# Last phase (shared expert, expert combine and gate): per-tile residual loads and stores, weights split ahead, deeper gather ring

A Trainium2 kernel in raw Bass, reviewed for correctness before it was run.

## The reference

~~~python
import numpy as np
import jax
import jax.numpy as jnp
def _softmax(x, axis=-1):
    return jax.nn.softmax(x, axis=axis)
def _gelu(x):
    return jax.nn.gelu(x, approximate=True)
def _silu(x):
    return jax.nn.silu(x)
def _sigmoid(x):
    return jax.nn.sigmoid(x)
def _layernorm(x, axis=-1, eps=1e-05):
    m = jnp.mean(x, axis=axis, keepdims=True)
    v = jnp.var(x, axis=axis, keepdims=True)
    return (x - m) / jnp.sqrt(v + eps)
def _scatter_add(tgt, idx, src, axis=0):
    return tgt.at[idx].add(src)
def _segment_sum(src, seg, n):
    return jax.ops.segment_sum(src, seg, n)
kernel_name = 'mk_recurrent_d2_jaxref_r8_6437e5'
def setup_inputs(seed: int=0):
    np.random.seed(seed)
    _w = jnp.asarray
    def _L0_attn_setup():
        import math
        import jax, jax.numpy as jnp
        import numpy as np
        HID = 256
        H = 16
        HKV = 8
        D = HID // H
        F = D
        SEQ = 256
        BATCH = 2
        THETA = 10000.0
        def _rotate_half(x):
            x1, x2 = (x[..., :x.shape[-1] // 2], x[..., x.shape[-1] // 2:])
            return jnp.concatenate((-x2, x1), axis=-1)
        def _softmax_kernel(x, R):
            n = jnp.sqrt(jnp.sum(x * x, axis=-1, keepdims=True))
            x = x / jnp.maximum(n, 1e-06)
            p = jnp.einsum('...d,ed->...e', x, R)
            feats = jnp.concatenate([jnp.sin(p), jnp.cos(p)], axis=-1)
            return feats / math.sqrt(F)
        key = jax.random.key(seed)
        ks = jax.random.split(key, 10)
        s = lambda k, shape, scale=0.02: jax.random.normal(k, shape, dtype=jnp.float32) * scale
        return {'hidden_states': jax.random.normal(ks[0], (BATCH, SEQ, HID), dtype=jnp.float32), 'Wq': s(ks[1], (HID, HID)), 'bq': s(ks[2], (HID,)), 'Wk': s(ks[3], (HKV * D, HID)), 'bk': s(ks[4], (HKV * D,)), 'Wv': s(ks[5], (HKV * D, HID)), 'bv': s(ks[6], (HKV * D,)), 'Wo': s(ks[7], (HID, HID)), 'bo': s(ks[8], (HID,)), 'rand_matrix': jax.random.normal(ks[9], (F // 2, D), dtype=jnp.float32)}
    _L0_attn_in = _L0_attn_setup()
    def _L0_ffn_setup():
        import jax, jax.numpy as jnp
        import numpy as np
        from functools import partial
        SEQ, BATCH, HIDDEN = (256, 4, 256)
        FFN = 176
        N_EXPERTS = 8
        TOP_K = 2
        EPS = 1e-20
        key = jax.random.key(seed)
        k0, k1, k2, k3 = jax.random.split(key, 4)
        x = jax.random.normal(k0, (SEQ, BATCH, HIDDEN), dtype=jnp.float32)
        wg = jax.random.normal(k1, (N_EXPERTS, HIDDEN), dtype=jnp.float32) * 0.02
        w1 = jax.random.normal(k2, (N_EXPERTS, HIDDEN, 2 * FFN), dtype=jnp.float32) * 0.02
        w2 = jax.random.normal(k3, (N_EXPERTS, FFN, HIDDEN), dtype=jnp.float32) * 0.02
        return {'x': x, 'wg': wg, 'w1': w1, 'w2': w2}
    _L0_ffn_in = _L0_ffn_setup()
    def _L1_attn_setup():
        import jax, jax.numpy as jnp
        import numpy as np
        N_HEADS = 16
        key = jax.random.key(seed)
        ks = jax.random.split(key, 9)
        B, S, D = (2, 256, 256)
        s = 0.02
        return {'X': jax.random.normal(ks[0], (B, S, D), jnp.float32), 'Wq': jax.random.normal(ks[1], (D, D), jnp.float32) * s, 'bq': jax.random.normal(ks[2], (D,), jnp.float32) * s, 'Wk': jax.random.normal(ks[3], (D, D), jnp.float32) * s, 'bk': jax.random.normal(ks[4], (D,), jnp.float32) * s, 'Wv': jax.random.normal(ks[5], (D, D), jnp.float32) * s, 'bv': jax.random.normal(ks[6], (D,), jnp.float32) * s, 'Wo': jax.random.normal(ks[7], (D, D), jnp.float32) * s, 'bo': jax.random.normal(ks[8], (D,), jnp.float32) * s}
    _L1_attn_in = _L1_attn_setup()
    def _L1_ffn_setup():
        import jax, jax.numpy as jnp
        import numpy as np
        B, S, H = (4, 128, 256)
        E, K, I, SI = (16, 4, 176, 704)
        def _silu_mul(gu, inter):
            return jax.nn.silu(gu[:, :inter]) * gu[:, inter:]
        key = jax.random.key(seed)
        ks = jax.random.split(key, 7)
        s = 0.02
        return {'hidden_states': jax.random.normal(ks[0], (B, S, H), jnp.float32), 'gate_w': jax.random.normal(ks[1], (E, H), jnp.float32) * s, 'expert_gate_up': jax.random.normal(ks[2], (E, 2 * I, H), jnp.float32) * s, 'expert_down': jax.random.normal(ks[3], (E, H, I), jnp.float32) * s, 'shared_gate_up': jax.random.normal(ks[4], (2 * SI, H), jnp.float32) * s, 'shared_down': jax.random.normal(ks[5], (H, SI), jnp.float32) * s, 'shared_gate_vec': jax.random.normal(ks[6], (1, H), jnp.float32) * s}
    _L1_ffn_in = _L1_ffn_setup()
    _d = {'L0_attn_hidden_states': _L0_attn_in['hidden_states'], 'L0_attn_Wq': _L0_attn_in['Wq'], 'L0_attn_bq': _L0_attn_in['bq'], 'L0_attn_Wk': _L0_attn_in['Wk'], 'L0_attn_bk': _L0_attn_in['bk'], 'L0_attn_Wv': _L0_attn_in['Wv'], 'L0_attn_bv': _L0_attn_in['bv'], 'L0_attn_Wo': _L0_attn_in['Wo'], 'L0_attn_bo': _L0_attn_in['bo'], 'L0_attn_rand_matrix': _L0_attn_in['rand_matrix'], 'L0_ffn_wg': _L0_ffn_in['wg'], 'L0_ffn_w1': _L0_ffn_in['w1'], 'L0_ffn_w2': _L0_ffn_in['w2'], 'L1_attn_Wq': _L1_attn_in['Wq'], 'L1_attn_bq': _L1_attn_in['bq'], 'L1_attn_Wk': _L1_attn_in['Wk'], 'L1_attn_bk': _L1_attn_in['bk'], 'L1_attn_Wv': _L1_attn_in['Wv'], 'L1_attn_bv': _L1_attn_in['bv'], 'L1_attn_Wo': _L1_attn_in['Wo'], 'L1_attn_bo': _L1_attn_in['bo'], 'L1_ffn_gate_w': _L1_ffn_in['gate_w'], 'L1_ffn_expert_gate_up': _L1_ffn_in['expert_gate_up'], 'L1_ffn_expert_down': _L1_ffn_in['expert_down'], 'L1_ffn_shared_gate_up': _L1_ffn_in['shared_gate_up'], 'L1_ffn_shared_down': _L1_ffn_in['shared_down'], 'L1_ffn_shared_gate_vec': _L1_ffn_in['shared_gate_vec']}
    _x0 = _d['L0_attn_hidden_states']
    _d['L0_attn_hidden_states'] = jax.random.normal(jax.random.fold_in(jax.random.key(seed), 1), (4, 1024, 256), dtype=_x0.dtype)
    del _x0
    return _d
def reference(L0_attn_hidden_states, L0_attn_Wq, L0_attn_bq, L0_attn_Wk, L0_attn_bk, L0_attn_Wv, L0_attn_bv, L0_attn_Wo, L0_attn_bo, L0_attn_rand_matrix, L0_ffn_wg, L0_ffn_w1, L0_ffn_w2, L1_attn_Wq, L1_attn_bq, L1_attn_Wk, L1_attn_bk, L1_attn_Wv, L1_attn_bv, L1_attn_Wo, L1_attn_bo, L1_ffn_gate_w, L1_ffn_expert_gate_up, L1_ffn_expert_down, L1_ffn_shared_gate_up, L1_ffn_shared_down, L1_ffn_shared_gate_vec):
    def _L0_attn_ref(hidden_states, Wq, bq, Wk, bk, Wv, bv, Wo, bo, rand_matrix):
        import math
        import jax, jax.numpy as jnp
        import numpy as np
        HID = 256
        H = 16
        HKV = 8
        D = HID // H
        F = D
        SEQ = 256
        BATCH = 2
        THETA = 10000.0
        def _rotate_half(x):
            x1, x2 = (x[..., :x.shape[-1] // 2], x[..., x.shape[-1] // 2:])
            return jnp.concatenate((-x2, x1), axis=-1)
        def _softmax_kernel(x, R):
            n = jnp.sqrt(jnp.sum(x * x, axis=-1, keepdims=True))
            x = x / jnp.maximum(n, 1e-06)
            p = jnp.einsum('...d,ed->...e', x, R)
            feats = jnp.concatenate([jnp.sin(p), jnp.cos(p)], axis=-1)
            return feats / math.sqrt(F)
        b, s, _ = hidden_states.shape
        q = (hidden_states @ Wq.T + bq).reshape(b, s, H, D).transpose(0, 2, 1, 3)
        k = (hidden_states @ Wk.T + bk).reshape(b, s, HKV, D).transpose(0, 2, 1, 3)
        v = (hidden_states @ Wv.T + bv).reshape(b, s, HKV, D).transpose(0, 2, 1, 3)
        inv_freq = 1.0 / THETA ** (jnp.arange(0, D, 2, dtype=jnp.float32) / D)
        freqs = jnp.arange(s, dtype=jnp.float32)[:, None] * inv_freq[None, :]
        emb = jnp.concatenate((freqs, freqs), axis=-1)
        cos = jnp.cos(emb)[None, None, :, :]
        sin = jnp.sin(emb)[None, None, :, :]
        q = q * cos + _rotate_half(q) * sin
        k = k * cos + _rotate_half(k) * sin
        rep = H // HKV
        k = jnp.repeat(k, rep, axis=1)
        v = jnp.repeat(v, rep, axis=1)
        qp = _softmax_kernel(q, rand_matrix)
        kp = _softmax_kernel(k, rand_matrix)
        kv = jnp.einsum('bhsf,bhsd->bsfd', kp, v)
        out = jnp.einsum('bhsf,bsfd->bhsd', qp, kv)
        out = out.reshape(b, s, HID)
        return out @ Wo.T + bo
    def _L0_ffn_ref(x, wg, w1, w2):
        import jax, jax.numpy as jnp
        import numpy as np
        from functools import partial
        SEQ, BATCH, HIDDEN = (256, 4, 256)
        FFN = 176
        N_EXPERTS = 8
        TOP_K = 2
        EPS = 1e-20
        S, B, H = x.shape
        T = B * S
        xt = jnp.transpose(x, (1, 0, 2)).reshape(T, H)
        logits = xt @ wg.T
        scores = jax.nn.softmax(logits, axis=-1)
        topk_w, topk_i = jax.lax.top_k(scores, TOP_K)
        topk_w = topk_w / (jnp.sum(topk_w, axis=-1, keepdims=True) + EPS)
        C = jnp.zeros((T, N_EXPERTS), dtype=xt.dtype)
        C = C.at[jnp.arange(T)[:, None], topk_i].add(topk_w)
        def step(acc, inputs):
            w1e, w2e, ce = inputs
            h = xt @ w1e
            a, b = jnp.split(h, 2, axis=-1)
            y = jax.nn.silu(a) * b @ w2e
            return (acc + ce[:, None] * y, None)
        out0 = jnp.zeros((T, H), dtype=xt.dtype)
        out, _ = jax.lax.scan(step, out0, (w1, w2, C.T))
        return jnp.transpose(out.reshape(B, S, H), (1, 0, 2))
    def _L1_attn_ref(X, Wq, bq, Wk, bk, Wv, bv, Wo, bo):
        import jax, jax.numpy as jnp
        import numpy as np
        N_HEADS = 16
        B, S, D = X.shape
        H = N_HEADS
        d_head = D // H
        scale = jnp.asarray(1.0 / np.sqrt(np.sqrt(d_head)), X.dtype)
        Q = (X @ Wq.T + bq).reshape(B, S, H, d_head) * scale
        K = (X @ Wk.T + bk).reshape(B, S, H, d_head) * scale
        V = (X @ Wv.T + bv).reshape(B, S, H, d_head)
        scores = jnp.einsum('bqhd,bkhd->bhqk', Q, K)
        causal = jnp.tril(jnp.ones((S, S), bool))
        scores = jnp.where(causal[None, None], scores, -jnp.inf)
        attn = jax.nn.softmax(scores.astype(jnp.float32), axis=-1).astype(X.dtype)
        out = jnp.einsum('bhqk,bkhd->bqhd', attn, V).reshape(B, S, D)
        return out @ Wo.T + bo
    def _L1_ffn_ref(hidden_states, gate_w, expert_gate_up, expert_down, shared_gate_up, shared_down, shared_gate_vec):
        import jax, jax.numpy as jnp
        import numpy as np
        B, S, H = (4, 128, 256)
        E, K, I, SI = (16, 4, 176, 704)
        def _silu_mul(gu, inter):
            return jax.nn.silu(gu[:, :inter]) * gu[:, inter:]
        orig_shape = hidden_states.shape
        x = hidden_states.reshape(-1, H)
        router_logits = x @ gate_w.T
        routing_probs = jax.nn.softmax(router_logits.astype(jnp.float32), axis=-1)
        topk_w, topk_idx = jax.lax.top_k(routing_probs, K)
        topk_w = topk_w / topk_w.sum(axis=-1, keepdims=True)
        topk_w = topk_w.astype(x.dtype)
        combine = (jax.nn.one_hot(topk_idx, E, dtype=x.dtype) * topk_w[..., None]).sum(1)
        shared = _silu_mul(x @ shared_gate_up.T, SI) @ shared_down.T
        shared = shared * jax.nn.sigmoid(x @ shared_gate_vec.T)
        def step(acc, ew):
            w_gu, w_d, cw = ew
            h = _silu_mul(x @ w_gu.T, I)
            return (acc + h @ w_d.T * cw[:, None], None)
        acc0 = jnp.zeros_like(x)
        sparse, _ = jax.lax.scan(step, acc0, (expert_gate_up, expert_down, combine.T))
        return (shared + sparse).reshape(orig_shape)
    x = L0_attn_hidden_states
    xn = _layernorm(x, axis=-1)
    s = _L0_attn_ref(xn, L0_attn_Wq, L0_attn_bq, L0_attn_Wk, L0_attn_bk, L0_attn_Wv, L0_attn_bv, L0_attn_Wo, L0_attn_bo, L0_attn_rand_matrix)
    g = _silu(_L0_ffn_ref(xn, L0_ffn_wg, L0_ffn_w1, L0_ffn_w2))
    x = x + s * g
    xn = _layernorm(x, axis=-1)
    s = _L1_attn_ref(xn, L1_attn_Wq, L1_attn_bq, L1_attn_Wk, L1_attn_bk, L1_attn_Wv, L1_attn_bv, L1_attn_Wo, L1_attn_bo)
    g = _silu(_L1_ffn_ref(xn, L1_ffn_gate_w, L1_ffn_expert_gate_up, L1_ffn_expert_down, L1_ffn_shared_gate_up, L1_ffn_shared_down, L1_ffn_shared_gate_vec))
    x = x + s * g
    return x
_drawn_inputs = setup_inputs
def setup_inputs(seed=0):
    import zlib
    import numpy as np
    out = dict(_drawn_inputs(seed))
    spreads = {}
    factors = {'L0_attn_Wq': 8.0,
     'L0_attn_bq': 8.0,
     'L0_attn_Wk': 8.0,
     'L0_attn_bk': 8.0,
     'L0_attn_Wv': 8.0,
     'L0_attn_bv': 8.0,
     'L0_attn_Wo': 8.0,
     'L0_attn_bo': 8.0,
     'L0_attn_rand_matrix': 8.0,
     'L0_ffn_wg': 8.0,
     'L0_ffn_w1': 8.0,
     'L0_ffn_w2': 8.0,
     'L1_attn_Wq': 8.0,
     'L1_attn_bq': 8.0,
     'L1_attn_Wk': 8.0,
     'L1_attn_Wv': 8.0,
     'L1_attn_bv': 8.0,
     'L1_attn_Wo': 8.0,
     'L1_attn_bo': 8.0,
     'L1_ffn_gate_w': 8.0,
     'L1_ffn_expert_gate_up': 8.0,
     'L1_ffn_expert_down': 8.0,
     'L1_ffn_shared_gate_up': 8.0,
     'L1_ffn_shared_down': 8.0,
     'L1_ffn_shared_gate_vec': 8.0}
    for name, (base, spread) in spreads.items():
        noise = np.random.default_rng([zlib.crc32(name.encode()), seed]).standard_normal(out[name].shape)
        drawn = base * np.exp(spread * noise) if base else spread * noise
        out[name] = jnp.asarray(drawn.astype(out[name].dtype))
    for name, factor in factors.items():
        out[name] = (out[name] * factor).astype(out[name].dtype)
    return out
~~~

## The kernel before

This version passed the check below.

Parts that the change does not touch are left out, as marked.

~~~python
from contextlib import ExitStack, contextmanager
import concourse.bass as bass
from concourse import mybir
F32 = mybir.dt.float32
F32R = mybir.dt.float32r
BF16 = mybir.dt.bfloat16
ALU = mybir.AluOpType
ACT = mybir.ActivationFunctionType
AX = mybir.AxisListType
P = 128
BATCH, SEQ, HID = 4, 1024, 256
TOKENS = BATCH * SEQ
TILES = TOKENS // P
KT = HID // P
CHUNK = 512
CHUNKS = TOKENS // CHUNK
TPC = CHUNK // P
HEADS, D = 16, 16
KV_HEADS = 8
QK_HEADS = HEADS + KV_HEADS
SHARE = -2.0 * (HEADS // KV_HEADS) / D
RF = D // 2
POS_TILES = SEQ // P
EPS = 1e-5
NEG = -1e30
ROUND = 1.5 * 2.0 ** 23
TWO_PI = 6.283185005187988
MID = 176
# ... lines 29 to 31 left out
SHARED = 704
MIDS = -(-SHARED // P)
HALF = MID // 2
WU = 2 * MID
WE = KT * WU + 2 * HID
WT = 2 * KT * P + HID
W0 = HID + 2 * KV_HEADS * D + E0
SLOTS0, SLOTS1 = TOKENS * TOP0 // P + E0 - 1, TOKENS * TOP1 // P + E1 - 1
EMPTY = [-(-s // TILES) for s in (SLOTS0, SLOTS1)]
GH = 4
GROUPS = HEADS // GH
STRIP = 32
QK_TILES = 2 * HID // P
STACK = 4 * D
ROWS = STACK + 2
ROUNDS = GROUPS * BATCH
PADDED = 96
SPAN = SEQ // CHUNK
# ... lines 50 to 58 left out
def new_semaphore(nc, ctx, name):
    handle = ctx.enter_context(nc.semaphore(name))
# ... lines 61 to 77 left out
def tile_statistics(nc, ctx, tag, x_sb, mean_rstd):
    stats = ctx.enter_context(nc.sbuf_tensor(f"{tag}_stats", [P, 2, 6], F32))
    stats_step, aggr_step = new_semaphore(nc, ctx, f"{tag}_stats_step"), new_semaphore(nc, ctx, f"{tag}_aggr_step")
# ... lines 81 to 85 left out
def standardise(nc, tag, mean_rstd, statistics, load=None, shared=None):
    LOADS = TILES // 4
    with phase(nc, shared) as (ctx, block):
        def sem(name):
            return new_semaphore(nc, ctx, f"{tag}_{name}")
# ... lines 91 to 114 left out
def split_weights(nc, tag, pairs, loads, scale=(), shared=None):
    with phase(nc, shared) as (ctx, block):
        w_in = new_semaphore(nc, ctx, f"{tag}_w_in")
        hi_done = new_semaphore(nc, ctx, f"{tag}_hi_done")
        lo_done = new_semaphore(nc, ctx, f"{tag}_lo_done")
        scaled = new_semaphore(nc, ctx, f"{tag}_scaled")
        @block.sync
        def _(sp):
            for dst, src in loads:
                sp.dma_start(dst, src).then_inc(w_in, 16)
        @block.vector
        def _(dve):
            dve.wait_ge(w_in, 16 * len(loads))
            for dst, src, factor in scale:
                dve.tensor_scalar(dst, src, factor, None, ALU.mult).then_inc(scaled, 1)
            if scale:
                dve.wait_ge(scaled, len(scale))
            for raw, hi, lo in pairs:
                dve.tensor_copy(hi, raw).then_inc(hi_done, 1)
            for n, (raw, hi, lo) in enumerate(pairs):
                dve.wait_ge(hi_done, n + 1)
                dve.tensor_tensor(lo, raw, hi.bitcast(F32), ALU.subtract).then_inc(lo_done, 1)
            if pairs:
                dve.wait_ge(lo_done, len(pairs))
# ... lines 139 to 160 left out
def first_attention(nc, x_sb, rows, mean_rstd, xs_dram, logits, w_all, bias, cos, sin, rblk, ident, o_dram, shared=None):
    NQ, NQK = HEADS * D, QK_HEADS * D
    NE = E0
    with phase(nc, shared) as (ctx, block):
        def sem(name):
            return new_semaphore(nc, ctx, f"fa_{name}")
        def sb(name, shape, dt=F32):
            return ctx.enter_context(nc.sbuf_tensor(f"fa_{name}", shape, dt))
        def ps(name, shape, n):
            return [ctx.enter_context(nc.psum_tensor(f"fa_{name}{i}", shape, F32)) for i in range(n)]
        BATCHED = 4
# ... lines 172 to 182 left out
        A = sb("A", [P, 2, HEADS, KV_HEADS])
# ... lines 184 to 195 left out
        def _(sp):
# ... lines 197 to 200 left out
            def empty(t, i, b):
                for xs, wide in zip(xs_dram, EMPTY):
                    sp.dma_start(xs.rearrange("(p t) n -> p t n", p=P)[:, bass.ds(t * wide, wide), :].rearrange("p t n -> p (t n)"),
                                 blank[:, 0:wide * HID]).then_inc(emptied, 16)
            def store(t, i, b):
                seq = sp.snap(b) if not isinstance(b, int) else b
                sp.wait_ge(out_done, t + 1)
                sp.dma_start(o_dram[bass.ds(seq, 1), :, i * P:(i + 1) * P, :].rearrange("b h s d -> s (b h) d"),
                             out[:, i % 2, :].rearrange("p (h d) -> p h d", d=D)).then_inc(stored[i % 2], 16)
            in_steps(sp, (0, empty), (1, keep), (13, store), first=16)
            sp.wait_ge(emptied, 32 * TILES)
            for i in range(2):
                sp.wait_ge(kept[i], 8 * TILES)
                sp.wait_ge(stored[i], 8 * TILES)
        @block.vector
        def _(dve):
# ... lines 217 to 287 left out
        def _(act):
# ... lines 289 to 332 left out
            def take_out(t, i, b):
                act.wait_ge(sums_done, t + 1)
                if late(t, 2):
                    act.wait_ge(stored[i % 2], (t - i % 2) * 8)
                act.activation(out[:, i % 2, :], psO[:, 0:NQ], ACT.Copy).then_inc(out_done, 1)
            in_steps(act, (0, high_half), (1, take_qkv), (9, sines), (1, take_v), (1, keep_logits), (2, keep_rotT), (12, take_out),
# ... lines 339 to 404 left out
def project_second(nc, x_sb, mean_rstd, XT_hi, XT_lo, logits, w_qk, w_vr, bias_qk, bias_v, ident, qk_dram, v_dram, xt_dram, shared=None):
    BUFS = 4
    QK_LAG = 5
    assert BUFS == TPC == QK_TILES
    NV = HID + RW1
    with phase(nc, shared) as (ctx, block):
        def sem(name):
            return new_semaphore(nc, ctx, f"ps_{name}")
        def sb(name, shape, dt=F32):
            return ctx.enter_context(nc.sbuf_tensor(f"ps_{name}", shape, dt))
        def ps(name, shape, n):
            return [ctx.enter_context(nc.psum_tensor(f"ps_{name}{i}", shape, F32)) for i in range(n)]
# ... lines 417 to 459 left out
        def _(act):
# ... lines 461 to 482 left out
            in_steps(act, (0, high_half), (QK_LAG, qk_high_half), (2, keep_logits), (QK_LAG + 1, save))
            act.wait_ge(saved, 32 * CHUNKS)
        @block.gpsimd
        def _(pool):
# ... lines 487 to 523 left out
        def _(sp):
# ... lines 525 to 530 left out
            def store_qk(k, i, b):
# ... lines 532 to 535 left out
                for half, st in enumerate((qk_hi, qk_lo)):
                    dst = qk_dram[half, side].rearrange("(b g) r n -> b (g r) n", g=GROUPS)[bass.ds(b, 1), rows, first:first + CHUNK]
                    sp.dma_start(dst.rearrange("a r n -> r (a n)"), st[:, m, :].bitcast(F32)).then_inc(qk_stored[m], 16)
            def keep_rows(t, i, b):
                sp.wait_ge(xn_done, t + 1)
# ... lines 541 to 547 left out
def route(nc, tag, logits, E, TOP, guard, NT, before, every, tile_ids, pos, wts, te, sig=None, shared=None):
    T = TILES
    with phase(nc, shared) as (ctx, block):
        def sem(name):
            return new_semaphore(nc, ctx, f"{tag}_{name}")
        def sb(name, shape, dt=F32):
            return ctx.enter_context(nc.sbuf_tensor(f"{tag}_{name}", shape, dt))
# ... lines 555 to 561 left out
        psR = ctx.enter_context(nc.psum_tensor(f"{tag}_psR", [P, CHUNK], F32))
# ... lines 563 to 571 left out
        def _(dve):
            s = Steps(dve, steps)
            s.link(dve.tensor_reduce(top[:, :], logits[:, :, 0:E], AX.X, ALU.max))
            dve.tensor_tensor(prob[:, :, :], logits[:, :, 0:E], over(top[:, :]), ALU.subtract).then_inc(shifted, 1)
            dve.wait_ge(exp_done, 1)
            s.link(dve.tensor_reduce(total[:, :], prob[:, :, :], AX.X, ALU.add))
# ... lines 578 to 661 left out
def sparse_experts(nc, tag, E, NT, te, w_hi, w_lo, xs_dram, ys_dram, ident, shared=None):
    XR, YR = 4, 4
    with phase(nc, shared) as (ctx, block):
        def sem(name):
            return new_semaphore(nc, ctx, f"{tag}_{name}")
        def sb(name, shape, dt=F32):
            return ctx.enter_context(nc.sbuf_tensor(f"{tag}_{name}", shape, dt))
        def ps(name):
            return [ctx.enter_context(nc.psum_tensor(f"{tag}_{name}{i}", [P, CHUNK], F32)) for i in range(2)]
# ... lines 671 to 680 left out
        def _(sp):
            def load(t, i, b):
# ... lines 683 to 685 left out
                sp.dma_start(xs[:, i % XR, :], xs_dram.rearrange("(t p) n -> t p n", p=P)[bass.ds(row, 1)]
                             .rearrange("a p n -> p (a n)")).then_inc(x_in[i % XR], 16)
            def store(t, i, b):
                row = sp.snap(t) if not isinstance(t, int) else t
                sp.wait_ge(y_out, t + 1)
                sp.dma_start(ys_dram.rearrange("(t p) n -> t p n", p=P)[bass.ds(row, 1)].rearrange("a p n -> p (a n)"),
                             ys[:, i % YR, :]).then_inc(stored[i % YR], 16)
            in_steps(sp, (0, load), (XR + 3, store), tiles=NT)
            for i in range(YR):
                sp.wait_ge(stored[i], 16 * len(range(i, NT, YR)))
        @block.tensor
        def _(pe):
# ... lines 698 to 758 left out
        def _(dve):
# ... lines 760 to 774 left out
            def take(t, i, b):
                dve.wait_ge(down_done, t + 1)
                if late(t, YR):
                    dve.wait_ge(stored[i % YR], (t - i % YR) * 4)
                dve.tensor_copy(ys[:, i % YR, :], psY[i % 2][:, 0:HID]).then_inc(y_out, 1)
            in_steps(dve, (0, x_low), (1, gated), (2, h_low), (3, take), tiles=NT)
def gather(pool, y_dram, pos, dst, tile, TOP, got):
    for k in range(TOP):
        pool.indirect_dma_start(dst[:, k, :], None, y_dram, bass.IndirectOffsetOnAxis(pos[:, tile, k:k + 1], 0)).then_inc(got, 16)
def gate_first(nc, tag, y_dram, pos, wts, got, x_sb, s_sb, x1_dram, count, shared=None):
    with phase(nc, shared) as (ctx, block):
        def sem(name):
            return new_semaphore(nc, ctx, f"{tag}_{name}")
        R, STEP = len(got), 4
        y = ctx.enter_context(nc.sbuf_tensor(f"{tag}_y", [P, R, TOP0, HID], F32))
        c = ctx.enter_context(nc.sbuf_tensor(f"{tag}_c", [P, 2, HID], F32))
        first_done, comb_done, gate_done, mul_done, sum_done, stored = (
            sem(x) for x in ("first_done", "comb_done", "gate_done", "mul_done", "sum_done", "stored"))
        @block.gpsimd
        def _(pool):
            for t in range(TILES):
                if t >= R:
                    pool.wait_ge(comb_done, t - R + 1)
                gather(pool, y_dram, pos, y[:, t % R, :, :], t, TOP0, got[t % R])
        @block.scalar
        def _(act):
            for t in range(TILES + 1):
                if t < TILES:
                    act.wait_ge(got[t % R], 16 * TOP0 * (t // R + 1))
                    if t >= 2:
                        act.wait_ge(mul_done, t - 1)
# ... lines 806 to 810 left out
        def _(dve):
            for t in range(TILES + 1):
# ... lines 813 to 817 left out
                if t:
# ... lines 819 to 821 left out
                    dve.wait_ge(mul_done, u + 1)
                    dve.tensor_tensor(x_sb[:, u, :], s_sb[:, u, :], x_sb[:, u, :], ALU.add).then_inc(sum_done, 1)
                    dve.wait_ge(sum_done, u + 1)
                    count(dve, u)
        @block.sync
        def _(sp):
            for t in range(TILES // STEP):
                sp.wait_ge(sum_done, (t + 1) * STEP)
                sp.dma_start(x1_dram[t * STEP:(t + 1) * STEP].rearrange("t p n -> p t n"), x_sb[:, t * STEP:(t + 1) * STEP, :])\
                    .then_inc(stored, 16)
            sp.wait_ge(stored, 16 * (TILES // STEP))
def shared_and_gate(nc, tag, w_dram, xt_dram, y_dram, pos, wts, got, sig, x_dram, s_dram, out_dram, shared=None):
    NM = MIDS
    with phase(nc, shared) as (ctx, block):
        def sem(name):
            return new_semaphore(nc, ctx, f"{tag}_{name}")
        def sb(name, shape, dt=F32):
            return ctx.enter_context(nc.sbuf_tensor(f"{tag}_{name}", shape, dt))
        RAW, R = 6, len(got)
        raw = sb("raw", [P, RAW, WT])
        w_hi, w_lo = sb("w_hi", [P, NM, WT], F32R), sb("w_lo", [P, NM, WT], F32R)
        X_hi, X_lo = sb("X_hi", [P, 2, KT, CHUNK], F32R), sb("X_lo", [P, 2, KT, CHUNK], F32R)
        h = sb("h", [P, 2, CHUNK])
        h_hi, h_lo = sb("h_hi", [P, 2, CHUNK], F32R), sb("h_lo", [P, 2, CHUNK], F32R)
        y = sb("y", [P, R, TOP1, HID])
        c = sb("c", [P, TPC, HID])
        xt, stt = sb("xt", [P, 2, TPC, HID]), sb("stt", [P, 2, TPC, HID])
        psG, psU = ([ctx.enter_context(nc.psum_tensor(f"{tag}_{n}{i}", [P, CHUNK], F32)) for i in range(2)] for n in ("psG", "psU"))
        psY = [ctx.enter_context(nc.psum_tensor(f"{tag}_psY{i}", [P, TPC, HID], F32)) for i in range(2)]
        w_in = [sem(f"w_in{i}") for i in range(RAW)]
        xt_in, g_in, stored = ([sem(f"{n}{i}") for i in range(2)] for n in ("xt_in", "g_in", "stored"))
        (hiw_done, low_done, up_done, silu_done, h_done, hi_done, lo_done, down_done, y_done, first_done, part_done, comb_done,
         gate_done, mul_done, sum_done) = (sem(x) for x in (
             "hiw_done", "low_done", "up_done", "silu_done", "h_done", "hi_done", "lo_done", "down_done", "y_done", "first_done",
             "part_done", "comb_done", "gate_done", "mul_done", "sum_done"))
        N = CHUNKS * NM
        @block.sync
        def _(sp):
            def features(g):
                if g >= 2:
                    sp.wait_ge(up_done, (g - 1) * NM)
                for half, X in enumerate((X_hi, X_lo)):
                    sp.dma_start(X[:, g % 2, :, :].bitcast(F32), xt_dram[half, g]).then_inc(xt_in[g % 2], 16)
            def residual(g):
                if g >= 2:
                    sp.wait_ge(stored[g % 2], 16 * (g // 2))
                for src, dst in ((x_dram, xt), (s_dram, stt)):
                    sp.dma_start(dst[:, g % 2, :, :], src[g * TPC:(g + 1) * TPC].rearrange("t p n -> p t n")).then_inc(g_in[g % 2], 16)
            def store(g):
                sp.wait_ge(sum_done, (g + 1) * TPC)
                sp.dma_start(out_dram[g * TPC:(g + 1) * TPC].rearrange("t p n -> p t n"), xt[:, g % 2, :, :])\
                    .then_inc(stored[g % 2], 16)
            features(0)
            for w in range(NM):
                sp.dma_start(raw[:, w, :], w_dram[w]).then_inc(w_in[w], 16)
            features(1)
            residual(0)
            residual(1)
            for g in range(CHUNKS):
                if g + 2 < CHUNKS:
                    features(g + 2)
                store(g)
                if g + 2 < CHUNKS:
                    residual(g + 2)
            for i in range(2):
                sp.wait_ge(stored[i], 16 * CHUNKS // 2)
        @block.gpsimd
        def _(pool):
            for t in range(TILES):
                if t >= R:
                    pool.wait_ge(part_done, (t - R + 1) * (TOP1 - 1))
                gather(pool, y_dram, pos, y[:, t % R, :, :], t, TOP1, got[t % R])
        @block.scalar
        def _(act):
            def weights(w):
                act.wait_ge(w_in[w], 16)
                act.activation(w_hi[:, w, :], raw[:, w, :], ACT.Copy).then_inc(hiw_done, 1)
            def tile(g, j):
                n, b = g * NM + j, (g * NM + j) % 2
                act.wait_ge(up_done, n + 1)
                if n >= 2:
                    act.wait_ge(lo_done, n - 1)
                act.activation(h[:, b, :], psG[b][:, :], ACT.Silu).then_inc(silu_done, 1)
            def high(g, j):
                n, b = g * NM + j, (g * NM + j) % 2
                act.wait_ge(h_done, n + 1)
                if n >= 2:
                    act.wait_ge(down_done, n - 1)
                act.activation(h_hi[:, b, :], h[:, b, :], ACT.Copy).then_inc(hi_done, 1)
            def first(t):
                act.wait_ge(got[t % R], 16 * TOP1 * (t // R + 1))
                if t >= TPC:
                    act.wait_ge(mul_done, t - TPC + 1)
                act.activation(c[:, t % TPC, :], y[:, t % R, 0, :], ACT.Copy, scale=wts[:, t, 0:1]).then_inc(first_done, 1)
            def gate(t):
                act.wait_ge(comb_done, t + 1)
                act.activation(c[:, t % TPC, :], c[:, t % TPC, :], ACT.Silu).then_inc(gate_done, 1)
            for g in range(CHUNKS):
                for j in range(NM):
                    if g == 0:
                        weights(j)
                    tile(g, j)
                    if g and j < TPC:
                        gate((g - 1) * TPC + j)
                    high(g, j)
                    if j >= NM - TPC:
                        first(g * TPC + j - (NM - TPC))
            for q in range(TPC):
                gate((CHUNKS - 1) * TPC + q)
        @block.vector
        def _(dve):
            def weights(w):
                dve.wait_ge(hiw_done, w + 1)
                dve.tensor_tensor(w_lo[:, w, :], raw[:, w, :], w_hi[:, w, :].bitcast(F32), ALU.subtract).then_inc(low_done, 1)
            def gated(g, j):
                n, b = g * NM + j, (g * NM + j) % 2
                dve.wait_ge(silu_done, n + 1)
                dve.tensor_tensor(h[:, b, :], h[:, b, :], psU[b][:, :], ALU.mult).then_inc(h_done, 1)
            def low(g, j):
                n, b = g * NM + j, (g * NM + j) % 2
                dve.wait_ge(hi_done, n + 1)
                if n >= 2:
                    dve.wait_ge(down_done, n - 1)
                dve.tensor_tensor(h_lo[:, b, :], h[:, b, :], h_hi[:, b, :].bitcast(F32), ALU.subtract).then_inc(lo_done, 1)
            def parts(t):
                dve.wait_ge(first_done, t + 1)
                a = c[:, t % TPC, :]
                for k in range(1, TOP1):
                    dve.scalar_tensor_tensor(a, y[:, t % R, k, :], wts[:, t, k:k + 1], a, ALU.mult, ALU.add).then_inc(part_done, 1)
                    dve.wait_ge(part_done, t * (TOP1 - 1) + k)
            def collect(t):
                dve.wait_ge(y_done, t // TPC + 1)
                a = c[:, t % TPC, :]
                dve.scalar_tensor_tensor(a, psY[t // TPC % 2][:, t % TPC, :], sig[:, t:t + 1], a, ALU.mult, ALU.add)\
                   .then_inc(comb_done, 1)
            def finish(t):
                g, q = divmod(t, TPC)
                dve.wait_ge(gate_done, t + 1)
                dve.wait_ge(g_in[g % 2], 32 * (g // 2 + 1))
                s, x = stt[:, g % 2, q, :], xt[:, g % 2, q, :]
                dve.tensor_tensor(s, s, c[:, q, :], ALU.mult).then_inc(mul_done, 1)
                dve.wait_ge(mul_done, t + 1)
                dve.tensor_tensor(x, x, s, ALU.add).then_inc(sum_done, 1)
            for g in range(CHUNKS):
                for j in range(NM):
                    if g == 0:
                        weights(j)
                    gated(g, j)
                    if g and j < TPC:
                        collect((g - 1) * TPC + j)
                    low(g, j)
                    if g and j < TPC:
                        finish((g - 1) * TPC + j)
                    if j >= NM - TPC:
                        parts(g * TPC + j - (NM - TPC))
            for q in range(TPC):
                collect((CHUNKS - 1) * TPC + q)
            for q in range(TPC):
                finish((CHUNKS - 1) * TPC + q)
        @block.tensor
        def _(pe):
            def up(g, j):
                n, b = g * NM + j, (g * NM + j) % 2
                if g == 0:
                    pe.wait_ge(low_done, j + 1)
                if j == 0:
                    pe.wait_ge(xt_in[g % 2], 32 * (g // 2 + 1))
                if n >= 2:
                    pe.wait_ge(h_done, n - 1)
# ... lines 991 to 995 left out
            def down(g, j):
                n, b = g * NM + j, (g * NM + j) % 2
                pe.wait_ge(lo_done, n + 1)
                if j == 0 and g >= 2:
                    pe.wait_ge(comb_done, (g - 1) * TPC)
                for m in range(TPC):
                    ins = three_passes(pe, psY[g % 2][:, m, :], lambda k: h_hi[:, b, m * P:(m + 1) * P],
                                       lambda k: h_lo[:, b, m * P:(m + 1) * P],
                                       lambda k: w_hi[:, j, 2 * KT * P:WT], lambda k: w_lo[:, j, 2 * KT * P:WT], 1,
                                       first=j == 0 and m % 2 == 0, last=j == NM - 1, check=True)
                ins.then_inc(down_done, 1)
                if j == NM - 1:
                    pe.wait_ge(down_done, n + 1)
                    pe.sem_inc(y_done, 1)
            for n in range(N + 1):
                if n < N:
                    up(*divmod(n, NM))
                if n:
                    down(*divmod(n - 1, NM))
def causal_attention(nc, qk_dram, v_dram, ident, mask_qk, ident_b, m_dram, ao_dram, pos, rows, xs_dram, sent, shared=None):
    SLOTS = 3
    with phase(nc, shared) as (ctx, block):
        def sem(name):
            return new_semaphore(nc, ctx, f"ca_{name}")
        def sb(name, shape, dt=F32):
            return ctx.enter_context(nc.sbuf_tensor(f"ca_{name}", shape, dt))
        QS, KS = sb("QS", [PADDED, SLOTS, GH, SEQ], F32R), sb("KS", [PADDED, SLOTS, GH, SEQ], F32R)
        zero_rows = sb("zero_rows", [2, CHUNK])
        VA = sb("VA", [P, SLOTS, POS_TILES, GH * STRIP])
        PT = sb("PT", [P, 2, GH, CHUNK])
# ... lines 1026 to 1028 left out
        NU = len(units)
        steps = [(c, kt, max(kt * P - c * CHUNK, 0)) for c in range(SPAN) for kt in range((c + 1) * TPC)]
        NS = len(steps)
        cut_steps = [s for s, (c, kt, _) in enumerate(steps) if kt * P >= c * CHUNK]
        WHOLE, FIRST = 7, NU * 7 // 16
        ORDER = "0u1u2u3uv"
        ahead = [list(range(FIRST + (NU - FIRST) * s // WHOLE, FIRST + (NU - FIRST) * (s + 1) // WHOLE)) if s < WHOLE else
                 list(range(FIRST * (s - WHOLE) // (NS - WHOLE), FIRST * (s - WHOLE + 1) // (NS - WHOLE))) for s in range(NS)]
        assert NS * GH % SLOTS == 0
        last_step = [max(s for s, (c, _, _) in enumerate(steps) if c == cc) for cc in range(SPAN)]
        part = sb("part", [P, SPAN, GH, POS_TILES])
        maxima = sb("maxima", [P, GH, POS_TILES])
        NR = GH * POS_TILES
        m_f, m_hi, m_lo = sb("m_f", [NR, P]), sb("m_hi", [NR, P], F32R), sb("m_lo", [NR, P], F32R)
        OT = sb("OT", [P, CHUNK])
# ... lines 1044 to 1046 left out
        psM = [ctx.enter_context(nc.psum_tensor(f"ca_psM{i}", [P, CHUNK], F32)) for i in range(SLOTS)]
        psS = [ctx.enter_context(nc.psum_tensor(f"ca_psS{i}", [P, CHUNK], F32)) for i in range(SLOTS)]
        psO = ctx.enter_context(nc.psum_tensor("ca_psO", [P, CHUNK], F32))
        psX = ctx.enter_context(nc.psum_tensor("ca_psX", [P, CHUNK], F32))
        (ones_done, zeros_done, unit_done, unit_out, whole_done, mT_done, m_neg, mhi_done, mlo_done, s_done, exp_done, cut_done, pv_done,
         ot_out, oT_done, sum_done, o_out, m_kept) = (sem(x) for x in (
             "ones_done", "zeros_done", "unit_done", "unit_out", "whole_done", "mT_done", "m_neg", "mhi_done", "mlo_done",
             "s_done", "exp_done", "cut_done", "pv_done", "ot_out", "oT_done", "sum_done", "o_out", "m_kept"))
        stack_in = [sem(f"stack_in{i}") for i in range(SLOTS)]
        m_in = [sem(f"m_in{i}") for i in range(SLOTS)]
        ao_stored = [sem("ao_stored0"), sem("ao_stored1")]
        LOADS = 10
# ... lines 1059 to 1067 left out
        def first(n):
            return isinstance(n, int) and n == 0
        @block.sync
        def _(sp):
            def pull(n, slot):
                at = sp.snap(n) if not isinstance(n, int) else n
                if not (isinstance(n, int) and n < SLOTS):
                    sp.wait_ge(oT_done, (n - SLOTS + 1) * SPAN)
                for side, dst, order in ((0, QS, (0, 0, 1, 1)), (1, KS, (0, 1, 0, 1))):
                    for r, half in enumerate(order):
                        sp.dma_start(dst[r * D:(r + 1) * D, slot, :, :].bitcast(F32),
# ... lines 1079 to 1143 left out
        def _(dve):
# ... lines 1145 to 1172 left out
            def divide(n, c):
                dve.wait_ge(oT_done, n * SPAN + c + 1)
                o4 = psX[:, :].rearrange("p (q h d) -> p q h d", q=TPC, h=GH)
                dve.reciprocal(rsum[:, :, :], o4[:, :, :, D]).then_inc(sum_done, 1)
                dve.wait_ge(sum_done, n * SPAN + c + 1)
                if not first(n):
                    dve.wait_ge(ao_stored[c], n * 16)
# ... lines 1180 to 1318 left out
def project_out(nc, tag, o_tile, keep, s_dram, ident, wo_dram, bo_dram, scale, E, w_dram, w_hi, w_lo, shared=None):
    with phase(nc, shared) as (ctx, block):
        def sem(name):
            return new_semaphore(nc, ctx, f"{tag}_{name}")
        def sb(name, shape):
            return ctx.enter_context(nc.sbuf_tensor(f"{tag}_{name}", shape, F32))
        BUFS, RAW = 4, 2
        APART = TILES // E
# ... lines 1327 to 1332 left out
        psT = [ctx.enter_context(nc.psum_tensor(f"{tag}_psT{i}", [P, HID], F32)) for i in range(2)]
        psS = [ctx.enter_context(nc.psum_tensor(f"{tag}_psS{i}", [P, HID], F32)) for i in range(2)]
# ... lines 1335 to 1341 left out
        def _(sp):
            def load(t, i, b):
                if late(t, BUFS):
                    sp.wait_ge(oT_done, t - (BUFS - 1))
                src = o_tile(b, i)
                sp.dma_start(o_st[:, i % BUFS, :].rearrange("p (g n) -> p g n", g=src.shape[1]), src)\
                    .then_inc(staged[i % BUFS], 16)
            def weights(t, i, b):
                if i % APART:
                    return
                e = expert(t, b, i)
                at = sp.snap(e) if not isinstance(e, int) else e
                r = i // APART % RAW
                if late(t, RAW * APART):
                    sp.wait_ge(low_done, e - (RAW - 1))
                sp.dma_start(raw[:, r, :], w_dram[bass.ds(at, 1)].rearrange("a p n -> p (a n)")).then_inc(raw_in[r], 16)
            sp.dma_start(wo[:], wo_dram).then_inc(wo_in, 16)
            sp.dma_start(bo[:], bo_dram.partition_broadcast(P)).then_inc(bo_in, 16)
            in_steps(sp, (0, load), (0, weights))
        @block.tensor
        def _(pe):
# ... lines 1363 to 1379 left out
        def _(act):
# ... lines 1381 to 1385 left out
            def high(t, i, b):
# ... lines 1387 to 1390 left out
                act.wait_ge(raw_in[r], (e - r) * (16 // RAW) + 16)
                act.activation(w_hi[:, bass.ds(e, 1), :].rearrange("p a n -> p (a n)"), raw[:, r, :], ACT.Copy).then_inc(hiw_done, 1)
            def store(t, i, b):
                row = act.snap(t) if not isinstance(t, int) else t
                act.wait_ge(s_out, t + 1)
                act.dma_start(s_dram[bass.ds(row, 1), :, :].rearrange("a p n -> p (a n)"), s_sb[:, i % BUFS, :])\
                   .then_inc(stored[i % BUFS], 16)
            if keep is not None:
                in_steps(act, (0, take), (0, high))
            else:
                in_steps(act, (0, take), (0, high), (2, store))
                for i in range(BUFS):
                    act.wait_ge(stored[i], 16 * TILES // BUFS)
        @block.vector
        def _(dve):
            def add_bias(t, i, b):
                dve.wait_ge(s_done, t + 1)
                if keep is None and late(t, BUFS):
                    dve.wait_ge(stored[i % BUFS], (t - i % BUFS) * 4)
                dst = s_sb[:, i % BUFS, :] if keep is None else tile_of(keep, t)
                dve.scalar_tensor_tensor(dst, psS[i % 2][:], scale, bo[:], ALU.mult, ALU.add).then_inc(s_out, 1)
            def low(t, i, b):
                if i % APART:
# ... lines 1414 to 1417 left out
                dve.wait_ge(hiw_done, e + 1)
                dve.tensor_tensor(w_lo[:, one, :].rearrange("p a n -> p (a n)"), raw[:, r, :],
                                  w_hi[:, one, :].rearrange("p a n -> p (a n)").bitcast(F32), ALU.subtract).then_inc(low_done, 1)
            dve.wait_ge(bo_in, 16)
            in_steps(dve, (1, add_bias), (0, low))
            dve.wait_ge(low_done, E)
def build(nc, a, out):
    x_v = a["x"].rearrange("(t p) n -> t p n", p=P)
    out_v = out.rearrange("b (t p) n -> (b t) p n", p=P)
    def dram(name, shape):
        return nc.dram_tensor(name, shape, F32, kind="Internal").ap()
# ... lines 1429 to 1433 left out
    ao_dram = dram("ao_scratch", [ROUNDS, POS_TILES, P, GH * D])
    x1_dram = dram("x1_scratch", [TILES, P, HID])
    xt_dram = dram("xt_scratch", [2, CHUNKS, P, KT, CHUNK])
    xs_dram = [dram(f"xs{n}_scratch", [EMPTY[n] * TILES * P, HID]) for n in range(2)]
    ys_dram = [dram(f"ys{n}_scratch", [s * P, HID]) for n, s in enumerate((SLOTS0, SLOTS1))]
    with ExitStack() as top:
        def sb(ctx, name, shape, dt=F32):
            return ctx.enter_context(nc.sbuf_tensor(name, shape, dt))
        ident = sb(top, "ident", [P, P])
        mean_rstd = sb(top, "mean_rstd", [P, TILES, 2])
        logits = sb(top, "logits", [P, TILES, RW1])
        before, every = sb(top, "before", [P, P]), sb(top, "every", [P, P])
        tile_ids = sb(top, "tile_ids", [1, SLOTS1])
        pos = [sb(top, f"pos{n}", [P, TILES, k], mybir.dt.uint32) for n, k in enumerate((TOP0, TOP1))]
        wts = [sb(top, f"wts{n}", [P, TILES, k]) for n, k in enumerate((TOP0, TOP1))]
        te = [sb(top, f"te{n}", [1, s], mybir.dt.int32) for n, s in enumerate((SLOTS0, SLOTS1))]
        sig = sb(top, "sig", [P, TILES])
        sent = [[new_semaphore(nc, top, f"sent{n}_{i}") for i in range(8)] for n in range(2)]
        got = [[new_semaphore(nc, top, f"got{n}_{i}") for i in range(4)] for n in range(2)]
        def row(ap):
            return ap.rearrange("(a n) -> a n", a=1)
        with ExitStack() as held:
            x_sb = sb(held, "x_sb", [P, TILES, HID])
            with ExitStack() as first:
                s0 = sb(first, "s0", [P, TILES, HID])
                with ExitStack() as c2:
                    xn = sb(c2, "xn0", [P, TILES, HID])
                    with ExitStack() as c3:
                        w_raw = sb(c3, "wqkvr0_raw", [P, KT, W0])
                        w_all = [sb(c3, f"wqkvr0_{half}", [P, KT, W0], F32R) for half in ("hi", "lo")]
                        rblk, bias_raw = sb(c3, "rblk", [P, 64]), sb(c3, "bias0_raw", [2, W0])
                        cos, sin = sb(c3, "cos", [P, POS_TILES, D]), sb(c3, "sin", [P, POS_TILES, D])
                        with phase(nc) as start:
                            split_weights(nc, "w0", [(w_raw[:], w_all[0][:], w_all[1][:])], [
                                (ident[:], a["ident"]), (w_raw[:], a["wqkvr0"]), (rblk[:], a["rblk"]),
                                (bias_raw[:], a["bias0"].partition_broadcast(2)), (cos[:], a["cos"]), (sin[:], a["sin"]), (before[:], a["before"]),
                                (every[:], a["every"]), (tile_ids[:], row(a["tile_ids"]))], shared=start)
# ... lines 1471 to 1476 left out
                    w_hi, w_lo = (c2.enter_context(t) for t in (nc.sbuf_tensor("ffn0_hi", [P, E0, WE], F32R),
                                                                nc.sbuf_tensor("ffn0_lo", [P, E0, WE], F32R)))
# ... lines 1479 to 1491 left out
                with phase(nc) as middle:
                    statistics = tile_statistics(nc, middle[0], "ln1", x_sb, mean_rstd)
                    gate_first(nc, "g0", ys_dram[0], pos[0], wts[0], got[0], x_sb, s0, x1_dram, statistics[0], middle)
                    split_weights(nc, "w1", [(w_raw[:, :, 0:2 * HID], wqk[0][:], wqk[1][:]),
                                             (w_raw[:, :, 2 * HID:], wvr[0][:], wvr[1][:])],
# ... lines 1497 to 1511 left out
        with ExitStack() as c:
# ... lines 1513 to 1516 left out
            sparse_experts(nc, "f1", E1, SLOTS1, te[1], w_hi, w_lo, xs_dram[1], ys_dram[1], ident)
        shared_and_gate(nc, "g1", a["shared1"], xt_dram, ys_dram[1], pos[1], wts[1], got[1], sig, x1_dram, s1_dram, out_v)
def masks(nc, ident_b, mask_qk, shared=None):
    with phase(nc, shared) as (ctx, block):
        filled = new_semaphore(nc, ctx, "mk_filled")
        done = new_semaphore(nc, ctx, "mk_done")
# ... lines 1523 to 1533 left out
def kernel(**inputs):
# ... lines 1535 to 1579 left out
    aps = {k: nc.dram_tensor(f"in_{k}", v.shape, mybir.dt.from_np(v.dtype), kind="ExternalInput").ap() for k, v in a.items()}
    out = nc.dram_tensor("out_0", (BATCH, SEQ, HID), F32, kind="ExternalOutput").ap()
# ... lines 1582 to 1585 left out
~~~

## The change

The change shortens the start and the tail of the final phase. Residual loads and output stores go tile by tile instead of four tiles at a time, each with its own semaphore per buffer slot. An output tile can then leave as soon as its sum exists, and its slot can be refilled soon after.

The first weight block is fetched before the features. The high/low split of the shared weights runs up to two blocks ahead of the matmuls that use them. The gather ring of the second expert layer grows from four tiles to eight, so the indirect loads can start earlier.

~~~diff
--- before.py
+++ after.py
@@ -848,44 +848,50 @@
         xt, stt = sb("xt", [P, 2, TPC, HID]), sb("stt", [P, 2, TPC, HID])
         psG, psU = ([ctx.enter_context(nc.psum_tensor(f"{tag}_{n}{i}", [P, CHUNK], F32)) for i in range(2)] for n in ("psG", "psU"))
         psY = [ctx.enter_context(nc.psum_tensor(f"{tag}_psY{i}", [P, TPC, HID], F32)) for i in range(2)]
         w_in = [sem(f"w_in{i}") for i in range(RAW)]
-        xt_in, g_in, stored = ([sem(f"{n}{i}") for i in range(2)] for n in ("xt_in", "g_in", "stored"))
+        xt_in = [sem(f"xt_in{i}") for i in range(2)]
+        g_in, stored = ([[sem(f"{n}{i}_{q}") for q in range(TPC)] for i in range(2)] for n in ("g_in", "stored"))
         (hiw_done, low_done, up_done, silu_done, h_done, hi_done, lo_done, down_done, y_done, first_done, part_done, comb_done,
          gate_done, mul_done, sum_done) = (sem(x) for x in (
              "hiw_done", "low_done", "up_done", "silu_done", "h_done", "hi_done", "lo_done", "down_done", "y_done", "first_done",
              "part_done", "comb_done", "gate_done", "mul_done", "sum_done"))
         N = CHUNKS * NM
+        AHEAD = [list(range(3))] + [[j + 2] if j + 2 < NM else [] for j in range(1, NM)]
         @block.sync
         def _(sp):
             def features(g):
                 if g >= 2:
                     sp.wait_ge(up_done, (g - 1) * NM)
                 for half, X in enumerate((X_hi, X_lo)):
                     sp.dma_start(X[:, g % 2, :, :].bitcast(F32), xt_dram[half, g]).then_inc(xt_in[g % 2], 16)
-            def residual(g):
+            def residual(t):
+                g, q = divmod(t, TPC)
                 if g >= 2:
-                    sp.wait_ge(stored[g % 2], 16 * (g // 2))
+                    sp.wait_ge(stored[g % 2][q], 16 * (g // 2))
                 for src, dst in ((x_dram, xt), (s_dram, stt)):
-                    sp.dma_start(dst[:, g % 2, :, :], src[g * TPC:(g + 1) * TPC].rearrange("t p n -> p t n")).then_inc(g_in[g % 2], 16)
-            def store(g):
-                sp.wait_ge(sum_done, (g + 1) * TPC)
-                sp.dma_start(out_dram[g * TPC:(g + 1) * TPC].rearrange("t p n -> p t n"), xt[:, g % 2, :, :])\
-                    .then_inc(stored[g % 2], 16)
+                    sp.dma_start(dst[:, g % 2, q, :], src[t]).then_inc(g_in[g % 2][q], 16)
+            def store(t):
+                g, q = divmod(t, TPC)
+                sp.wait_ge(sum_done, t + 1)
+                sp.dma_start(out_dram[t], xt[:, g % 2, q, :]).then_inc(stored[g % 2][q], 16)
+            sp.dma_start(raw[:, 0, :], w_dram[0]).then_inc(w_in[0], 16)
             features(0)
-            for w in range(NM):
+            for w in range(1, NM):
                 sp.dma_start(raw[:, w, :], w_dram[w]).then_inc(w_in[w], 16)
             features(1)
-            residual(0)
-            residual(1)
+            for t in range(2 * TPC):
+                residual(t)
             for g in range(CHUNKS):
                 if g + 2 < CHUNKS:
                     features(g + 2)
-                store(g)
-                if g + 2 < CHUNKS:
-                    residual(g + 2)
+                for t in range(g * TPC, (g + 1) * TPC):
+                    store(t)
+                    if t >= 1 and t + 2 * TPC - 1 < TILES:
+                        residual(t + 2 * TPC - 1)
             for i in range(2):
-                sp.wait_ge(stored[i], 16 * CHUNKS // 2)
+                for q in range(TPC):
+                    sp.wait_ge(stored[i][q], 16 * CHUNKS // 2)
         @block.gpsimd
         def _(pool):
             for t in range(TILES):
                 if t >= R:
@@ -918,9 +924,10 @@
                 act.activation(c[:, t % TPC, :], c[:, t % TPC, :], ACT.Silu).then_inc(gate_done, 1)
             for g in range(CHUNKS):
                 for j in range(NM):
                     if g == 0:
-                        weights(j)
+                        for w in AHEAD[j]:
+                            weights(w)
                     tile(g, j)
                     if g and j < TPC:
                         gate((g - 1) * TPC + j)
                     high(g, j)
@@ -956,17 +963,18 @@
                    .then_inc(comb_done, 1)
             def finish(t):
                 g, q = divmod(t, TPC)
                 dve.wait_ge(gate_done, t + 1)
-                dve.wait_ge(g_in[g % 2], 32 * (g // 2 + 1))
+                dve.wait_ge(g_in[g % 2][q], 32 * (g // 2 + 1))
                 s, x = stt[:, g % 2, q, :], xt[:, g % 2, q, :]
                 dve.tensor_tensor(s, s, c[:, q, :], ALU.mult).then_inc(mul_done, 1)
                 dve.wait_ge(mul_done, t + 1)
                 dve.tensor_tensor(x, x, s, ALU.add).then_inc(sum_done, 1)
             for g in range(CHUNKS):
                 for j in range(NM):
                     if g == 0:
-                        weights(j)
+                        for w in AHEAD[j]:
+                            weights(w)
                     gated(g, j)
                     if g and j < TPC:
                         collect((g - 1) * TPC + j)
                     low(g, j)
@@ -1448,9 +1456,9 @@
         wts = [sb(top, f"wts{n}", [P, TILES, k]) for n, k in enumerate((TOP0, TOP1))]
         te = [sb(top, f"te{n}", [1, s], mybir.dt.int32) for n, s in enumerate((SLOTS0, SLOTS1))]
         sig = sb(top, "sig", [P, TILES])
         sent = [[new_semaphore(nc, top, f"sent{n}_{i}") for i in range(8)] for n in range(2)]
-        got = [[new_semaphore(nc, top, f"got{n}_{i}") for i in range(4)] for n in range(2)]
+        got = [[new_semaphore(nc, top, f"got{n}_{i}") for i in range(4 + 4 * n)] for n in range(2)]
         def row(ap):
             return ap.rearrange("(a n) -> a n", a=1)
         with ExitStack() as held:
             x_sb = sb(held, "x_sb", [P, TILES, HID])
~~~

## The check

The check is the build for the chip, then a run in the instruction-level simulator with its race detector on. The run must end, and the outputs must be finite and agree with the reference within bounds. The ways it can end:

A. it passes
B. a data race: two accesses to the same memory (SBUF, PSUM or DRAM) that nothing orders, a PSUM bank conflict among them
C. a semaphore race: a wait that different increments can meet, or an increment or clear that is not ordered with a wait and can change what the wait sees
D. deadlock or hang: instructions wait on each other for ever, whether the build finds the cycle, the simulator stops, or the run times out
E. NaN or inf turns up in an output or on the way
F. wrong values: finite, but they differ from the reference by more than the check allows
G. a read of memory that was never written or still holds another tile's data, or an access out of bounds
H. the build refuses the kernel: no space, an operand or instruction that the hardware rules do not allow, or a check of the builder such as low-precision accumulation
I. the chip stops the program with an error

## The review, before the run

Numbers used: TILES = 32, CHUNKS = 8, TPC = 4, NM = 6, TOP1 = 4, and R = 8 for `got[1]`.

**Residual ring, the place that deserves the least trust.** `xt` and `stt` have eight slots (g % 2, q).
- The prologue issues `residual(0..7)` into eight distinct slots.
- The loop issues `residual(t + 7)` for `t >= 1 and t + 2 * TPC - 1 < TILES`, so t = 1..24 gives tiles 8..31, each once.
- `residual(t + 7)` reuses the slot of tile t − 1, whose store the same queue issued one trip earlier.
- It waits `stored[g % 2][q] >= 16 * (g // 2)`. Tile 8 needs 16, from store(0). Tile 31 needs 48, from stores 7, 15 and 23. Both match.
- The store waits `sum_done >= t + 1`. DVE reads `stt` for the last time in that add, so the same chain also frees `stt`.

**g_in.** Each tile adds 2 × 16 to its own semaphore, and `finish` waits `32 * (g // 2 + 1)`. The next pair on that semaphore is issued only after this tile's store has landed. No wait can be met by a later generation's partial increments.

**Final waits.** Each `stored[i][q]` receives four stores, 64 in all, and the wait is `16 * CHUNKS // 2` = 64.

**SP order and deadlock.**
- In trip g, `features(g + 2)` waits for the ups of groups 0..g. Before that, SP has only waited for sums up to tile 4g − 1, which DVE finishes in its trip g at j = 3.
- PE needs `features(g + 1)` for the next group, and that was issued in trip g − 1 ahead of its stores.
- `store(4g)` needs `finish(4g)`, whose residual is already queued. `residual(4g + 7)` goes out after it and is needed only in DVE trip g + 2 (or in the tail). There is no cycle.

**Weights ahead.** `AHEAD` is [[0,1,2],[3],[4],[5],[],[]], so every block appears once and in order.
- ACT's `weights` waits only on `w_in[w]`, and DVE's waits only on `hiw_done`.
- PE's `low_done >= j + 1` still names block j, because DVE increments in the same order.
- ACT blocks on `up_done` in `tile(0,0)` only after blocks 0..2 are converted. DVE can therefore supply `low_done = 1`, and PE proceeds.
- `raw` has six slots for six blocks and nothing is overwritten. `w_in[0]` is issued once, and the loop now starts at 1.

**Gather ring.**
- The pool reuses slot t % 8 after `part_done >= (t - 7) * 3`, which means all three parts of tile t − 8.
- ACT's read of k = 0 precedes those parts through `first_done`.
- The wait `16 * TOP1 * (t // R + 1)` scales with R. Each semaphore ends at 256, against 512 before.
- `got[0]` keeps four entries, so `gate_first` is unchanged.

**Unchanged orders that still hold.**
- `c` reuse is held by `mul_done`.
- `psY` reuse is held by `comb_done`.
- `X_hi`/`X_lo` reuse is held by `up_done`.
- PSUM use is unchanged: 2 + 2 + 4 banks.

**Space.**
- `y` grows from 16 KiB to 32 KiB per partition. The phase then needs about 134 KiB, plus roughly 7 KiB held at the top. The Trainium skill's page on SBUF gives about 208 KiB usable.
- The phase uses 39 semaphores against 27 before, and the top level holds 28. That is well below the 256 the skill's overview names. Other phases carry four more than before, which should not matter, though their full counts are not all visible.
- Up to 32 indirect loads may be queued instead of 16. At 128 rows each this is modest for the descriptor rings.

**Shapes.** `src[t]` and `out_dram[t]` are [128, 256]. `xt[:, g % 2, q, :]` is [128, 256]. Integer indexing already drops a dimension in `w_dram[w]`.

**Numerics.** The arithmetic and its order per element are untouched.

What remains is a hidden use of `got` or a limit of the builder on queued pool loads or semaphores.

Chances: A 93%, B 2%, C 1%, D 1.5%, E 0.2%, F 0.8%, G 0.5%, H 0.8%, I 0.2%.

Forecast: A.

## The result

The version passed the check.

## An earlier try

An earlier version of this change failed with a semaphore race:

~~~text
SemaphoreRace: SP (I-19336) waits for semaphore $216 g1_stored0 >= 16, which can be met by SP (I-19332) (incremented it to 16) and also by SP (I-19334) (incremented it to 32): on hardware the wait may pass after either.
~~~

From that version to this one:

~~~diff
--- before.py
+++ after.py
@@ -843,59 +843,60 @@
         X_hi, X_lo = sb("X_hi", [P, 2, KT, CHUNK], F32R), sb("X_lo", [P, 2, KT, CHUNK], F32R)
         h = sb("h", [P, 2, CHUNK])
         h_hi, h_lo = sb("h_hi", [P, 2, CHUNK], F32R), sb("h_lo", [P, 2, CHUNK], F32R)
         y = sb("y", [P, R, TOP1, HID])
         c = sb("c", [P, TPC, HID])
         xt, stt = sb("xt", [P, 2, TPC, HID]), sb("stt", [P, 2, TPC, HID])
         psG, psU = ([ctx.enter_context(nc.psum_tensor(f"{tag}_{n}{i}", [P, CHUNK], F32)) for i in range(2)] for n in ("psG", "psU"))
         psY = [ctx.enter_context(nc.psum_tensor(f"{tag}_psY{i}", [P, TPC, HID], F32)) for i in range(2)]
         w_in = [sem(f"w_in{i}") for i in range(RAW)]
-        xt_in, stored = ([sem(f"{n}{i}") for i in range(2)] for n in ("xt_in", "stored"))
-        g_in = [[sem(f"g_in{i}_{q}") for q in range(TPC)] for i in range(2)]
+        xt_in = [sem(f"xt_in{i}") for i in range(2)]
+        g_in, stored = ([[sem(f"{n}{i}_{q}") for q in range(TPC)] for i in range(2)] for n in ("g_in", "stored"))
         (hiw_done, low_done, up_done, silu_done, h_done, hi_done, lo_done, down_done, y_done, first_done, part_done, comb_done,
          gate_done, mul_done, sum_done) = (sem(x) for x in (
              "hiw_done", "low_done", "up_done", "silu_done", "h_done", "hi_done", "lo_done", "down_done", "y_done", "first_done",
              "part_done", "comb_done", "gate_done", "mul_done", "sum_done"))
         N = CHUNKS * NM
         AHEAD = [list(range(3))] + [[j + 2] if j + 2 < NM else [] for j in range(1, NM)]
         @block.sync
         def _(sp):
             def features(g):
                 if g >= 2:
                     sp.wait_ge(up_done, (g - 1) * NM)
                 for half, X in enumerate((X_hi, X_lo)):
                     sp.dma_start(X[:, g % 2, :, :].bitcast(F32), xt_dram[half, g]).then_inc(xt_in[g % 2], 16)
             def residual(t):
                 g, q = divmod(t, TPC)
                 if g >= 2:
-                    sp.wait_ge(stored[g % 2], 16 * (g // 2 - 1) * TPC + 16 * q + 16)
+                    sp.wait_ge(stored[g % 2][q], 16 * (g // 2))
                 for src, dst in ((x_dram, xt), (s_dram, stt)):
                     sp.dma_start(dst[:, g % 2, q, :], src[t]).then_inc(g_in[g % 2][q], 16)
             def store(t):
                 g, q = divmod(t, TPC)
                 sp.wait_ge(sum_done, t + 1)
-                sp.dma_start(out_dram[t], xt[:, g % 2, q, :]).then_inc(stored[g % 2], 16)
+                sp.dma_start(out_dram[t], xt[:, g % 2, q, :]).then_inc(stored[g % 2][q], 16)
             sp.dma_start(raw[:, 0, :], w_dram[0]).then_inc(w_in[0], 16)
             features(0)
             for w in range(1, NM):
                 sp.dma_start(raw[:, w, :], w_dram[w]).then_inc(w_in[w], 16)
             features(1)
             for t in range(2 * TPC):
                 residual(t)
             for g in range(CHUNKS):
                 if g + 2 < CHUNKS:
                     features(g + 2)
                 for t in range(g * TPC, (g + 1) * TPC):
                     store(t)
                     if t >= 1 and t + 2 * TPC - 1 < TILES:
                         residual(t + 2 * TPC - 1)
             for i in range(2):
-                sp.wait_ge(stored[i], 16 * TILES // 2)
+                for q in range(TPC):
+                    sp.wait_ge(stored[i][q], 16 * CHUNKS // 2)
         @block.gpsimd
         def _(pool):
             for t in range(TILES):
                 if t >= R:
                     pool.wait_ge(part_done, (t - R + 1) * (TOP1 - 1))
                 gather(pool, y_dram, pos, y[:, t % R, :, :], t, TOP1, got[t % R])
         @block.scalar
         def _(act):
             def weights(w):
~~~

## Why

**Store semaphores decide it.** Every tile's store now increments its own slot's semaphore: `sp.dma_start(out_dram[t], xt[:, g % 2, q, :]).then_inc(stored[g % 2][q], 16)`. The refill waits `sp.wait_ge(stored[g % 2][q], 16 * (g // 2))`.

At most one store is pending on each of the eight semaphores. Take tile t and the next user of its slot, t + 8. `store(t + 8)` needs `sum_done` for that tile, which needs `finish(t + 8)`, which needs the pair of loads from `residual(t + 8)`. SP issues those loads only after the wait on `store(t)`. So 16, 32 and 48 can each come from one store only, and the closing 64 only from the fourth.

**The earlier try shows the small slip.** It had the same order of stores and loads, but one `stored` semaphore per buffer half. For tile 8, g is 2 and q is 0, so its wait was 16 * 0 * 4 + 0 + 16 = 16.

The loop refills only from t = 1, with `residual(t + 2 * TPC - 1)`. Before the wait for tile 8, the queue has therefore issued `store(0)` and `store(1)`, both on `g1_stored0`. The tool named exactly two increments that can meet the wait for 16. If `store(1)` met it, the load of tile 8 into `xt[:, 0, 0, :]` could be issued before `store(0)` was complete.

The counts were right as totals. They did not say which store had landed. The Trainium skill's page on DMA gives the mechanism: a transfer's 16 increments come from engines that finish independently, and a transfer does not have to land in issue order. Splitting `stored` is the only repair in the diff between the tries, and the result went from a race to a pass.

**Loads share a semaphore safely.** The `xt` and `stt` loads of one tile both increment `g_in[g % 2][q]`. `finish` waits `32 * (g // 2 + 1)`, the full sum of everything issued so far, so no subset can meet it. A wait for 16 meant as "the first of the two" would be ambiguous (not run).

**Refill after the last read.** `store(t)` waits `sum_done >= t + 1`. That add is the last reader of `stt` and the last writer of `xt` for the tile. The store completes before the refill, which covers both buffers. In SP's code `residual(t + 7)` reuses the slot of tile t − 1, whose store stands one trip earlier. Had the refill of a slot stood before its store in the queue, SP would have waited for a store it had not yet issued (not run).

**Weights ahead.** `AHEAD` is [[0,1,2],[3],[4],[5],[],[]], so each block is split once and in order, and PE's `low_done >= j + 1` still means block j. ACT and DVE walk the same list.

A DVE list one block longer would hang (not run). DVE would wait for `hiw_done` of block 3 before `gated(0, 0)`. ACT reaches `weights(3)` only after `high(0, 0)`, which waits for that `gated`.

**Gather ring.** `y`, the slot index, the pool's `part_done` threshold and ACT's `got` threshold all use `R`, which is `len(got)`, so growing the list moves all of them together. The next gather into a slot follows the third part of tile t − 8. `got[0]` stays at four entries.

**What stays open.** The failed run's message names one race. Whether other waits of that version were ambiguous too is not shown by any run. No run isolates the weight lookahead or the deeper gather ring, and no timing is given.

## On a chip

The deeper ring lets the pool queue up to 32 indirect loads ahead instead of 16. The Trainium skill's page on hangs lists too many descriptors for the Pool queue's SBUF carveout as a cause of hangs, and no run shown measures this count on a chip. Whether the change saves time is also not shown.

## The review in hindsight

The forecast was right. What decided it was putting the trust question on the residual ring and enumerating it: t = 1..24 refills tiles 8..31, each into the slot of tile t − 1, with the wait on that slot's own semaphore.

There is one real gap. For `stored` the review says "Tile 8 needs 16, from store(0). Tile 31 needs 48, from stores 7, 15 and 23. Both match." Matching totals is not enough. The earlier try's totals matched too, and it failed.

The closing argument is that no second store on the same semaphore can be issued before the wait on the first. The review gave that argument for `g_in` ("No wait can be met by a later generation's partial increments") and left it unsaid for `stored`. The chain through `residual`, `finish` and `sum_done` in the printed code supplies it.

## What to carry to other kernels

When one large transfer is split into several, ask of each wait which increments could be pending when it runs, besides whether the total is right. A wait for part of what several in-flight DMAs add to one semaphore is ambiguous, even on a single queue. Give each buffer slot its own semaphore, or wait only for the full sum of what has been issued. Then check that the next transfer on that semaphore, whichever slot it serves, is issued only after that wait has passed, or once its issuer otherwise knows that everything the wait counts has landed.
